# A change to a kernel

A Trainium2 kernel in raw Bass. Each change is traced through the code before it is run; then its result is given, and at the end why.

## The kernel

This version passes the check below. Parts that the changes do not touch are left out, as marked.

~~~python
from contextlib import ExitStack
import concourse.bass as bass
from concourse import mybir
P = 128
BANK = 512
ALU = mybir.AluOpType
ACT = mybir.ActivationFunctionType
AX = mybir.AxisListType
F32 = mybir.dt.float32
F16 = mybir.dt.float16
BF16 = mybir.dt.bfloat16
I32 = mybir.dt.int32
# ... lines 13 to 18 left out
H_SCALE = 8.0
ADJ_SCALE = 256.0
SUP_SCALE = 64.0
class Tile:
    def __init__(self, half, odd):
        self.half, self.odd = half, odd
        self.n = half * 2 + odd
        self.fixed = isinstance(half, int)
    def __add__(self, k):
        return Tile(self.half + (self.odd + k) // 2, (self.odd + k) % 2)
    def within(self, a, b):
        return not self.fixed or a <= self.n < b
def fixed(n):
    return Tile(n // 2, n % 2)
def over_tiles(eng, step, first, loop, tail, end):
    for n in range(first, loop):
        step(fixed(n))
    if tail > loop:
        with eng.Fori(loop // 2, tail // 2) as i:
            step(Tile(i, 0))
            step(Tile(i, 1))
    for n in range(tail, end):
        step(fixed(n))
def wait(eng, sem, count):
    if not isinstance(count, int) or count > 0:
        eng.wait_ge(sem, count)
# ... lines 45 to 55 stand in the diff
    LAST = N - (T - 1) * P
    assert D == BANK and T % 2 == 0 and T >= 12 and 96 < LAST < P
    with ExitStack() as ctx:
        def sb(name, shape, dt):
            return ctx.enter_context(nc.sbuf_tensor(name, shape, dt))
        NP = T * P
        mem = {
            "x1": sb("x1", [P, T, D], F32),
            "sup": sb("sup", [P, T * D], F32),
            "work": sb("work", [P, 4 * NP], F32),
            "ident": sb("ident", [P, P], F32),
# ... lines 67 to 97 stand in the diff
        def sem(name):
            return ctx.enter_context(nc.semaphore(name))
        x1, ident, ones, bias = mem["x1"], mem["ident"], mem["ones"], mem["bias"]
        rstd, nmr, rows_out, h, flag = mem["rstd"], mem["nmr"], mem["rows_out"], mem["h"], mem["flag"]
        sup = [mem["sup"][:, k * T * D // 2:(k + 1) * T * D // 2].bitcast(F16)
               .rearrange("p (t d) -> p t d", d=D) for k in range(2)]
        sup_hi, sup_lo = sup
        work = mem["work"]
        adj_raw = [work[:, k * NP:(k + 1) * NP] for k in range(2)]
# ... lines 107 to 114 stand in the diff
        hT_lo = mem["hT"][:, 2 * D:4 * D].rearrange("p (k d) -> p k d", k=2)
        bn6 = sb("bn6", [P, 2, 6], F32)
        mv = sb("mv", [P, 2, 2], F32)
        ve = sb("ve", [P, 2], F32)
# ... lines 119 to 132 stand in the diff
        blank = sem("blank")
        ident_done = sem("ident_done")
        ones_done = sem("ones_done")
        w_hi_done = sem("w_hi_done")
        w_lo_done = sem("w_lo_done")
        linked = sem("linked")
        var_done = sem("var_done")
        root_done = sem("root_done")
        stat_done = sem("stat_done")
        h_done = sem("h_done")
        hT_done = sem("hT_done")
        hhi_done = sem("hhi_done")
        hlo_done = sem("hlo_done")
        sup_done = sem("sup_done")
# ... lines 147 to 155 stand in the diff
        h2_done = sem("h2_done")
        rows_done = sem("rows_done")
        row_ones = sem("row_ones")
# ... lines 159 to 171 stand in the diff
            load_x(fixed(0))
            load_x(fixed(1))
            sp.dma_start(w_raw, w0.rearrange("(c p) n -> p c n", p=P)).then_inc(w_in, 16)
# ... lines 175 to 198 stand in the diff
        @block.gpsimd
        def _(pool):
            nc.gpsimd.memset(ident[:], 0.0).then_inc(blank, 1)
            pool.wait_ge(blank, 1)
            nc.gpsimd.affine_select(out=ident[:], in_=ident[:], compare_op=ALU.not_equal, fill=1.0, base=0,
                                    pattern=[[-1, P]], channel_multiplier=1).then_inc(ident_done, 1)
            pool.wait_ge(bias_in, 16)
            def add_bias(t):
                pool.wait_ge(h_done, t.n + 1)
                nc.gpsimd.tensor_tensor(x1[:, t.n, :], x1[:, t.n, :], bias[:], ALU.add).then_inc(bias_added, 1)
            def add_rows(t):
# ... lines 210 to 215 stand in the diff
        def _(act):
            def root(n, count):
                act.wait_ge(var_done, count)
                nc.scalar.activation(sd[:, 0:n], ve[:, 0:n], ACT.Sqrt).then_inc(root_done, 1)
            def normalize(t):
                act.wait_ge(stat_done, t.half + 1)
                wait(act, hT_done, t.n - 1)
                nc.scalar.activation(h[:, t.odd, :], x1[:, t.n, :], ACT.Relu, bias=nmr[:, bass.ds(t.n, 1)],
                                     scale=rstd[:, bass.ds(t.n, 1)]).then_inc(h_done, 1)
# ... lines 225 to 256 stand in the diff
                nc.scalar.activation(rows_out[:, t.odd, :], x1[:, t.n, :], ACT.Relu,
# ... lines 258 to 271 stand in the diff
        def _(dve):
            def link(ins, count):
                ins.then_inc(linked, 1)
                dve.wait_ge(linked, count)
            def hold():
                nc.vector.memset(held[:], 0.0)
            def statistics(first, n, base):
                hold()
                for k in range(n):
                    ins = nc.vector.bn_stats(bn6[:, k, :], x1[:, first.n + k, :])
                link(ins, base + 1)
                hold()
                for k in range(n):
                    ins = nc.vector.bn_aggr(mv[:, k, :], bn6[:, k, :])
                link(ins, base + 2)
                nc.vector.tensor_scalar(ve[:, 0:n], mv[:, 0:n, 1], EPS, None, ALU.add).then_inc(var_done, 1)
            def scales(first, n, base, count):
                dve.wait_ge(root_done, count)
                link(nc.vector.reciprocal(r0[:, 0:n], sd[:, 0:n]), base + 3)
                link(nc.vector.tensor_tensor(r1[:, 0:n], r0[:, 0:n], r0[:, 0:n], ALU.mult), base + 4)
                link(nc.vector.tensor_tensor(r1[:, 0:n], r1[:, 0:n], ve[:, 0:n], ALU.mult), base + 5)
                link(nc.vector.tensor_scalar(r1[:, 0:n], r1[:, 0:n], -0.5, 1.5, ALU.mult, ALU.add), base + 6)
                link(nc.vector.tensor_tensor(rstd[:, bass.ds(first.n, n)], r0[:, 0:n], r1[:, 0:n], ALU.mult),
                     base + 7)
                nc.vector.scalar_tensor_tensor(out=nmr[:, bass.ds(first.n, n)], in0=mv[:, 0:n, 0], scalar=-1.0,
                                               in1=rstd[:, bass.ds(first.n, n)], op0=ALU.mult,
                                               op1=ALU.mult).then_inc(stat_done, 1)
            LINKS = 7
            nc.vector.memset(x1[96:P, T - 1, :], 0.0)
            for k in range(2):
                ins = nc.vector.memset(adj_raw[k][:, N:NP], 0.0)
            ins.then_inc(padded, 1)
# ... lines 304 to 374 stand in the diff
        @block.tensor
        def _(pe):
            def transpose_h(t):
                pe.wait_ge(h_done, t.n + 1)
                wait(pe, hlo_done, t.n - 1)
                for c in range(C):
                    mm = nc.tensor.transpose(ps_hT[t.odd][:, c * P:(c + 1) * P], h[:, t.odd, c * P:(c + 1) * P],
                                             ident[:])
                mm.then_inc(hT_done, 1)
            def times_w(t):
                pe.wait_ge(hlo_done, t.n + 1)
# ... lines 386 to 417 stand in the diff
                if s.within(-1, T - 1):
                    transpose_h(s + 1)
                if s.fixed and s.n == 0:
# ... lines 421 to 442 stand in the diff
    NP = T * P
    LAST = N - (T - 1) * P
    DK = D // HEADS
    E = pairs.shape[0]
    EROWS = max(r for r in range(1, P + 1) if E % r == 0)
    ECOLS = E // EROWS
    COLS = [(c, min(BANK, NP - c)) for c in range(0, NP, BANK)]
    assert N * N < 1 << 24
    assert DK == 64
    with ExitStack() as ctx:
        def sb(name, shape, dt):
            return ctx.enter_context(nc.sbuf_tensor(name, shape, dt))
        def sem(name):
            return ctx.enter_context(nc.semaphore(name))
        x1, ident, ones = mem["x1"], mem["ident"], mem["ones"]
        rstd, nmr = mem["rstd"], mem["nmr"]
# ... lines 459 to 465 stand in the diff
        x1_tile = mem["h"][:, 1, :]
        h2T = mem["hT"][:, 0:2 * D].bitcast(F32)
        qT = mem["hT"][:, 2 * D:4 * D].bitcast(F32)
        wide = [x1[:].rearrange("p t d -> p (t d)")[:, k * NP:(k + 1) * NP] for k in range(4)]
        bias_of, scale_of, score, factor = wide
        off_diag = mem["bias"][:, 0:P]
        diag = mem["bias"][:, P:2 * P]
        meanT = mem["bias"][:, 2 * P:3 * P]
        bqT = sb("bqT", [P, C], F32)
        bkT = sb("bkT", [P, C], F32)
        pair_ids = sb("pair_ids", [EROWS, ECOLS, 2], I32)
        places = sb("places", [EROWS, ECOLS], U32)
        place = sb("place", [EROWS, 1], U32)
        held = sb("held_scatter", [P, 1], F32)
        top = sb("top", [P, 1], F32)
        minus_top = sb("minus_top", [P, 1], F32)
        total = sb("total", [P, 1], F32)
        share = sb("share", [P, 1], F32)
# ... lines 484 to 490 stand in the diff
        wT_done = sem("wT_done")
        wT_kept = sem("wT_kept")
        h2_made = sem("h2_made")
        h2_kept = sem("h2_kept")
        h2T_done = sem("h2T_done")
        h2T_kept = sem("h2T_kept")
# ... lines 497 to 508 left out
        qh_kept = sem("qh_kept")
# ... lines 510 to 515 left out
        exp_done = sem("exp_done")
        factor_done = sem("factor_done")
        meanT_done = sem("meanT_done")
        meanT_kept = sem("meanT_kept")
        mean_used = sem("mean_used")
# ... lines 521 to 526 stand in the diff
        def _(sp):
            sp.dma_start(pair_ids[:], pairs.rearrange("(p c) k -> p c k", p=EROWS)).then_inc(small_in, 16)
            for k in range(C):
                sp.dma_start(bqT[:, k:k + 1], bq.rearrange("(c p a) -> c p a", p=P, a=1)[k]).then_inc(small_in, 16)
                sp.dma_start(bkT[:, k:k + 1], bk.rearrange("(c p a) -> c p a", p=P, a=1)[k]).then_inc(small_in, 16)
            sp.dma_start(x1_dram[0:(T - 1) * P, :].rearrange("(t p) d -> p t d", p=P),
                         x1[:, 0:T - 1, :]).then_inc(x1_saved, 16)
            sp.dma_start(x1_dram[(T - 1) * P:N, :], x1[0:LAST, T - 1, :]).then_inc(x1_saved, 16)
            for n in range(2 * C):
                w = wk if n < C else wq
                wait(sp, wT_done, n)
                sp.dma_start(w_rows, w[(n % C) * P:(n % C + 1) * P, :]).then_inc(w_rows_in, 16)
            sp.wait_ge(wide_clear, 1)
            with sp.Fori(0, T - 1) as t:
                sp.dma_start(listed_rows[bass.ds(t * P, P), :], score[:, 0:N]).then_inc(zeros_stored, 16)
            sp.dma_start(listed_rows[(T - 1) * P:N, :], score[0:LAST, 0:N]).then_inc(zeros_stored, 16)
            sp.wait_ge(zeros_stored, 16 * T)
            sp.wait_ge(scattered, 16 * ECOLS)
            def tile(t, rows):
                wait(sp, result_done, t)
                for a, b in row_parts(rows):
                    at = bass.ds(t * P + a, b - a)
                    sp.dma_start(bias_of[a:b, 0:N], adj[at, :]).then_inc(tile_in, 16)
                    sp.dma_start(scale_of[a:b, 0:N], listed_rows[at, :]).then_inc(tile_in, 16)
                    sp.dma_start(x1_tile[a:b, :], x1_dram[at, :]).then_inc(tile_in, 16)
                sp.wait_ge(result_done, t + 1)
                for a, b in row_parts(rows):
                    sp.dma_start(out[bass.ds(t * P + a, b - a), :], result[a:b, :]).then_inc(result_stored, 16)
# ... lines 555 to 558 left out
            sp.wait_ge(result_stored, 16 * (T - 1 + len(row_parts(LAST))))
        @block.gpsimd
        def _(pool):
# ... lines 562 to 564 left out
            for block_, fill in ((off_diag, 0.0), (diag, SELF_SCORE)):
                ins = nc.gpsimd.affine_select(out=block_, in_=block_, compare_op=ALU.not_equal, fill=fill, base=0,
                                              pattern=[[-1, P]], channel_multiplier=1)
            ins.then_inc(diag_done, 1)
            pool.wait_ge(places_done, 1)
            pool.wait_ge(zeros_stored, 16 * T)
            def scatter(j):
                wait(pool, scattered, j * 16)
                nc.gpsimd.tensor_copy(place[:], places[:, bass.ds(j, 1)]).then_inc(place_done, 1)
                pool.wait_ge(place_done, j + 1)
                nc.gpsimd.tensor_tensor(held[:], ones[:], ones[:], ALU.mult)
                nc.gpsimd.indirect_dma_start(out=listed_dram, in_=ones[0:EROWS, :], in_offset=None,
                                             out_offset=bass.IndirectOffsetOnAxis(ap=place[:], axis=0)
# ... lines 578 to 583 left out
        def _(act):
            def make_h2(t):
                wait(act, h2T_done, t)
                wait(act, h2_kept, t)
                nc.scalar.activation(h2_tile, x1[:, t, :], ACT.Relu, bias=nmr[:, bass.ds(t, 1)],
                                     scale=rstd[:, bass.ds(t, 1)]).then_inc(h2_made, 1)
                act.wait_ge(h2_made, t + 1)
                nc.scalar.activation(h2[:, t, :], h2_tile, ACT.Copy).then_inc(h2_kept, 1)
# ... lines 592 to 594 left out
            def tile(t):
                act.wait_ge(qh_done, t)
                nc.scalar.activation(h2_tile, h2[:, t, :], ACT.Copy).then_inc(q_tile, 1)
                for head in range(HEADS):
                    act.wait_ge(top_done, t * HEADS + head + 1)
# ... lines 600 to 605 stand in the diff
        def _(dve):
            for n in range(2 * C):
# ... lines 608 to 621 stand in the diff
                                                  bkT[:, c:c + 1], None, ALU.add)
                ins.then_inc(k_kept, 1)
            keep_k(0)
            with dve.Fori(1, T) as t:
                keep_k(t)
            dve.wait_ge(x1_saved, 32)
            dve.wait_ge(h2_kept, T)
            nc.vector.memset(x1[:], 0.0).then_inc(wide_clear, 1)
# ... lines 630 to 632 left out
            def tile(t, loads):
                made = [0]
                def link(ins):
                    made[0] += 1
                    ins.then_inc(chain, 1)
# ... lines 638 to 644 stand in the diff
                    ins = nc.vector.tensor_scalar(qT[:, c * P:(c + 1) * P], ps_P[:, c * P:(c + 1) * P],
                                                  bqT[:, c:c + 1], None, ALU.add)
                ins.then_inc(q_kept, 1)
                dve.wait_ge(tile_in, loads)
                link(nc.vector.tensor_scalar(bias_of, bias_of, 1.0, None, ALU.is_equal))
                link(nc.vector.scalar_tensor_tensor(out=scale_of, in0=scale_of, scalar=float(DK) ** -0.5,
                                                    in1=bias_of, op0=ALU.mult, op1=ALU.mult))
                link(nc.vector.tensor_scalar(bias_of, bias_of, -1.0, MASKED, ALU.add, ALU.mult))
                here = bass.ds(t * P, P)
                nc.vector.tensor_tensor(scale_of[:, here], scale_of[:, here], off_diag, ALU.mult)
                link(nc.vector.tensor_tensor(bias_of[:, here], bias_of[:, here], off_diag, ALU.mult))
                link(nc.vector.tensor_tensor(bias_of[:, here], bias_of[:, here], diag, ALU.add))
# ... lines 657 to 663 stand in the diff
                    link(nc.vector.tensor_tensor(score, score, bias_of, ALU.add))
                    link(nc.vector.tensor_reduce(top[:], score, AX.X, ALU.max))
                    nc.vector.tensor_scalar(minus_top[:], top[:], -1.0, None, ALU.mult).then_inc(top_done, 1)
                    dve.wait_ge(exp_done, t * HEADS + head + 1)
                    link(nc.vector.reciprocal(share[:], total[:]))
                    link(nc.vector.tensor_scalar(share[:], share[:], 1.0 / HEADS, None, ALU.mult))
                    if head == 0:
                        ins = nc.vector.tensor_scalar(factor, score, share[:], None, ALU.mult)
                    else:
                        ins = nc.vector.scalar_tensor_tensor(out=factor, in0=score, scalar=share[:], in1=factor,
                                                             op0=ALU.mult, op1=ALU.add)
                    ins.then_inc(factor_done, 1)
                    dve.wait_ge(factor_done, t * HEADS + head + 1)
                for j in range(T):
                    dve.wait_ge(meanT_done, t * T + j + 1)
                    wait(dve, mean_used, t * T + j)
# ... lines 680 to 686 stand in the diff
            tile(T - 1, 16 * LOADS * (T - 1 + len(row_parts(LAST))))
        @block.tensor
        def _(pe):
            for n in range(2 * C):
                pe.wait_ge(w_rows_in, 16 * (n + 1))
                wait(pe, wT_kept, n)
                for c in range(C):
                    mm = nc.tensor.transpose(ps_T[:, c * P:(c + 1) * P], w_rows[:, c * P:(c + 1) * P], ident[:])
                mm.then_inc(wT_done, 1)
            pe.wait_ge(wT_kept, 2 * C)
            def transpose_h2(done):
                for c in range(C):
                    mm = nc.tensor.transpose(ps_T[:, c * P:(c + 1) * P], h2_tile[:, c * P:(c + 1) * P], ident[:])
                mm.then_inc(done, 1)
            def project(wT, done):
                for c in range(C):
                    for k in range(C):
                        mm = nc.tensor.matmul(ps_P[:, c * P:(c + 1) * P], wT[:, k, c * P:(c + 1) * P],
                                              h2T[:, k * P:(k + 1) * P], start=(k == 0), stop=(k == C - 1))
                mm.then_inc(done, 1)
            def keys(t):
                pe.wait_ge(h2_made, t + 1)
                wait(pe, h2T_kept, t)
                transpose_h2(h2T_done)
                pe.wait_ge(h2T_kept, t + 1)
                wait(pe, k_kept, t)
# ... lines 713 to 717 left out
            pe.wait_ge(h2_kept, T)
            def tile(t):
                pe.wait_ge(q_tile, t + 1)
                wait(pe, qh_kept, t)
                transpose_h2(qh_done)
                pe.wait_ge(qh_kept, t + 1)
                wait(pe, q_kept, t)
                project(wqT, q_done)
                pe.wait_ge(q_kept, t + 1)
                for head in range(HEADS):
# ... lines 728 to 734 stand in the diff
                    wait(pe, meanT_kept, t * T + j)
                    nc.tensor.transpose(ps_M[:, 0:P], factor[:, j * P:(j + 1) * P], ident[:]).then_inc(meanT_done, 1)
# ... lines 737 to 743 stand in the diff
                tile(t)
_INS = ['x', 'adj', 'L0_gnn_weight', 'L0_gnn_bias', 'L1_gnn_rel_pair_index', 'L1_gnn_Wq', 'L1_gnn_bq',
        'L1_gnn_Wk', 'L1_gnn_bk']
def kernel(**inputs):
    import numpy as _np
# ... lines 749 to 753 left out
    for name in _INS:
        a = _np.ascontiguousarray(inputs[name])
        arrays[f"in_{name}_dram"] = a
        args.append(nc.dram_tensor(f"in_{name}_dram", a.shape, _mybir.dt.from_np(a.dtype), kind="ExternalInput").ap())
    args.append(nc.dram_tensor("out_0_dram", inputs['x'].shape, _mybir.dt.float32, kind="ExternalOutput").ap())
# ... lines 759 to 761 left out
~~~

## The check

Each version is built for the chip and then run in the instruction-level simulator with its race detector on. The run must end, and the outputs must be finite and agree with the reference within bounds. A version can fail by a data race, a semaphore race, a deadlock, NaN or inf, wrong values, a read of memory that it has not written, or a refusal by the build. The simulator fills memory that was never written with NaN and refuses most reads of bytes that still belong to an earlier tile.

## Change 1, to the kernel above

~~~diff
--- before.py
+++ after.py
@@ -45,11 +45,6 @@
 def row_parts(rows):
     full = rows - rows % 16
     return [(a, b) for a, b in ((0, full), (full, rows)) if b > a]
-def groups_of(blocks):
-    n = -(-blocks // 4)
-    n += n % 2
-    sizes = [blocks // n + (k < blocks % n) for k in range(n)]
-    return [(sum(sizes[:k]), sizes[k]) for k in range(n)]
 def gnn_kernel(nc, x, adj, w0, b0, pairs, wq, bq, wk, bk, out):
     N, D = x.shape
     T = -(-N // P)
@@ -67,31 +62,28 @@
             "ones": sb("ones", [P, 1], F32),
             "rstd": sb("rstd", [P, T], F32),
             "nmr": sb("nmr", [P, T], F32),
-            "weights": sb("weights", [P, 8 * D], F32),
+            "halves": sb("halves", [P, NP], F32),
+            "weights": sb("weights", [P, 4 * D], F32),
             "rows_out": sb("rows_out", [P, 2, D], F32),
             "h": sb("h", [P, 2, D], F32),
             "hT": sb("hT", [P, 4 * D], F16),
             "bias": sb("bias", [P, D], F32),
             "flag": sb("flag", [1, 1], I32),
         }
-        banks = [ctx.enter_context(nc.psum_tensor(f"bank{k}", [P, BANK], F32)) for k in range(8)]
-        layer0_and_diagonal(nc, mem, banks, x, adj, w0, b0, out)
+        psum = ctx.enter_context(nc.psum_tensor("psum", [P, 8, BANK], F32))
+        layer0_and_diagonal(nc, mem, psum, x, adj, w0, b0, out)
         ones_found = nc.values_load(mem["flag"][0:1, 0:1], min_val=0, max_val=P * NP)
         with nc.If(ones_found > 0):
-            attention_layer(nc, mem, banks, adj, pairs, wq, bq, wk, bk, out)
-def layer0_and_diagonal(nc, mem, banks, x, adj, w0, b0, out):
+            attention_layer(nc, mem, psum, adj, pairs, wq, bq, wk, bk, out)
+def layer0_and_diagonal(nc, mem, psum, x, adj, w0, b0, out):
     N, D = x.shape
     C = D // P
     T = -(-N // P)
     NP = T * P
     LAST = N - (T - 1) * P
-    GROUPS = groups_of(T)
-    G = len(GROUPS)
-    FIRST, LOOP = -4, 2
-    TAIL = T - 6
-    EARLY = {}
-    for g in range(G):
-        EARLY.setdefault(TAIL + g * 6 // G, []).append(g)
+    HALVES = 2
+    S_STEPS = (-4, 2, T - 6, T + 1)
+    M_STEPS = (-1, 2, T - 4, T)
     with ExitStack() as ctx:
         def sb(name, shape, dt):
             return ctx.enter_context(nc.sbuf_tensor(name, shape, dt))
@@ -107,8 +99,10 @@
         at = [work[:, (2 + k) * NP:(3 + k) * NP].bitcast(F16) for k in range(2)]
         at_hi = [a[:, 0:NP] for a in at]
         at_lo = [a[:, NP:2 * NP] for a in at]
-        w_raw = mem["weights"][:, 0:C * D].rearrange("p (c d) -> p c d", c=C)
-        w_halves = mem["weights"][:, C * D:2 * C * D].bitcast(F16)
+        nat_hi, nat_lo = (mem["halves"][:, k * NP // 2:(k + 1) * NP // 2].bitcast(F16) for k in range(2))
+        w_raw = adj_raw[1][:, 0:C * D].rearrange("p (c d) -> p c d", c=C)
+        scaled0 = work[:, 3 * NP:4 * NP]
+        w_halves = mem["weights"][:].bitcast(F16)
         w_hi = w_halves[:, 0:C * D].rearrange("p (c d) -> p c d", c=C)
         w_lo = w_halves[:, C * D:2 * C * D].rearrange("p (c d) -> p c d", c=C)
         hT_hi = mem["hT"][:, 0:2 * D].rearrange("p (k d) -> p k d", k=2)
@@ -119,14 +113,16 @@
         sd = sb("sd", [P, 2], F32)
         r0 = sb("r0", [P, 2], F32)
         r1 = sb("r1", [P, 2], F32)
-        is_one = sb("is_one", [P, max(n for _, n in GROUPS) * P], BF16)
-        ones_seen = sb("ones_seen", [P, T * G], F32)
+        ones_seen = sb("ones_seen", [P, T * HALVES], F32)
         held = sb("held", [P, 1], F32)
         ones_of_row = sb("ones_of_row", [P, 1], F32)
-        ps_hT, ps_sup, ps_adj, ps_acc = banks[0:2], banks[2:4], banks[4:6], banks[6:8]
+        ps_hT, ps_sup, ps_acc = ([psum[:, b + k, :] for k in range(2)] for b in (0, 2, 4))
+        ps_flag = psum[0:1, 6, 0:1]
+        is_one = psum[:, 0:4, :].rearrange("p b n -> p (b n)")[:, 0:NP // HALVES]
         x_in = [sem(f"x_in{k}") for k in range(2)]
         adj_in = [sem(f"adj_in{k}") for k in range(2)]
         stored = [sem(f"stored{k}") for k in range(2)]
+        passed = sem("passed")
         w_in = sem("w_in")
         bias_in = sem("bias_in")
         padded = sem("padded")
@@ -147,9 +143,11 @@
         shi_done = sem("shi_done")
         slo_done = sem("slo_done")
         bias_added = sem("bias_added")
-        adjT_done = sem("adjT_done")
+        scaled0_done = sem("scaled0_done")
         ahi_done = sem("ahi_done")
         alo_done = sem("alo_done")
+        hiT_in = [sem(f"hiT_in{k}") for k in range(2)]
+        loT_in = [sem(f"loT_in{k}") for k in range(2)]
         counted = sem("counted")
         acc_done = sem("acc_done")
         x1_done = sem("x1_done")
@@ -159,13 +157,15 @@
         all_ones = sem("all_ones")
         flag_done = sem("flag_done")
         block = ctx.enter_context(nc.Block())
+        def last(t):
+            return t.fixed and t.n == T - 1
         def parts(t):
-            return row_parts(LAST if t.fixed and t.n == T - 1 else P)
+            return row_parts(LAST if last(t) else P)
         @block.sync
         def _(sp):
             def load_x(t):
                 wait(sp, x_in[t.odd], t.half * 16)
-                if t.fixed and t.n == T - 1:
+                if last(t):
                     sp.wait_ge(padded, 1)
                 for a, b in parts(t):
                     sp.dma_start(x1[a:b, t.n, :], x[bass.ds(t.n * P + a, b - a), :]).then_inc(x_in[t.odd], 16)
@@ -175,24 +175,35 @@
             sp.dma_start(bias[:], b0.rearrange("(a d) -> a d", a=1).broadcast_to([P, D])).then_inc(bias_in, 16)
             over_tiles(sp, load_x, 2, 2, T - 2, T)
             def load_adj(t):
-                wait(sp, adjT_done, (t.n - 1) * G)
-                wait(sp, counted, (t.n - 1) * G)
                 for a, b in parts(t):
                     sp.dma_start(adj_raw[t.odd][a:b, 0:N],
                                  adj[bass.ds(t.n * P + a, b - a), :]).then_inc(adj_in[t.odd], 16)
+            def transpose_adj(t):
+                wait(sp, acc_done, t.n - 1)
+                sp.sem_inc(passed, 1)
+                for made, halves, slots, landed in ((ahi_done, nat_hi, at_hi, hiT_in), (alo_done, nat_lo, at_lo, loT_in)):
+                    sp.wait_ge(made, t.n + 1)
+                    sp.sem_inc(passed, 1)
+                    sp.dma_start_transpose(slots[t.odd].rearrange("p (j i) -> p j i", i=P),
+                                           halves).then_inc(landed[t.odd], 16)
             def store(t):
                 sp.wait_ge(rows_done, t.n + 1)
                 for a, b in parts(t):
                     sp.dma_start(out[bass.ds(t.n * P + a, b - a), :],
                                  rows_out[a:b, t.odd, :]).then_inc(stored[t.odd], 16)
+            sp.wait_ge(padded, 1)
             load_adj(fixed(0))
+            sp.wait_ge(w_lo_done, 1)
             load_adj(fixed(1))
             def step(m):
-                if m.within(0, T - 2):
-                    load_adj(m + 2)
+                if m.within(-1, T - 1):
+                    transpose_adj(m + 1)
+                if m.within(-1, T - 3):
+                    sp.wait_ge(counted, (m.n + 2) * HALVES)
+                    load_adj(m + 3)
                 if m.within(1, T):
                     store(m + -1)
-            over_tiles(sp, step, 0, 2, T - 4, T)
+            over_tiles(sp, step, *M_STEPS)
             store(fixed(T - 1))
             sp.wait_ge(stored[0], 16 * (T // 2))
             sp.wait_ge(stored[1], 16 * (T // 2 - 1 + len(row_parts(LAST))))
@@ -210,6 +221,12 @@
                 pool.wait_ge(h2_done, t.n + 1)
                 nc.gpsimd.tensor_tensor(rows_out[:, t.odd, :], rows_out[:, t.odd, :], x1[:, t.n, :],
                                         ALU.add).then_inc(rows_done, 1)
+            pool.wait_ge(adj_in[0], 16)
+            nc.gpsimd.tensor_scalar(scaled0, adj_raw[0], ADJ_SCALE, None, ALU.mult).then_inc(scaled0_done, 1)
+            pool.wait_ge(scaled0_done, 1)
+            nc.gpsimd.tensor_copy(nat_hi, scaled0).then_inc(ahi_done, 1)
+            pool.wait_ge(ahi_done, 1)
+            nc.gpsimd.tensor_tensor(nat_lo, scaled0, nat_hi, ALU.subtract).then_inc(alo_done, 1)
             over_tiles(pool, add_bias, 0, 0, T, T)
             over_tiles(pool, add_rows, 0, 0, T, T)
         @block.scalar
@@ -225,32 +242,30 @@
             def h_high(t):
                 act.wait_ge(hT_done, t.n + 1)
                 wait(act, sup_done, t.n - 1)
-                nc.scalar.activation(hT_hi[:, t.odd, :], ps_hT[t.odd][:], ACT.Copy,
+                nc.scalar.activation(hT_hi[:, t.odd, :], ps_hT[t.odd], ACT.Copy,
                                      scale=H_SCALE).then_inc(hhi_done, 1)
             def sup_high(t):
                 act.wait_ge(sup_done, t.n + 1)
-                nc.scalar.activation(sup_hi[:, t.n, :], ps_sup[t.odd][:], ACT.Copy,
+                nc.scalar.activation(sup_hi[:, t.n, :], ps_sup[t.odd], ACT.Copy,
                                      scale=SUP_SCALE / (W_SCALE * H_SCALE)).then_inc(shi_done, 1)
-            def adj_high(t, g):
-                b, n = GROUPS[g]
-                act.wait_ge(adjT_done, t.n * G + g + 1)
-                nc.scalar.activation(at_hi[t.odd][:, b * P:(b + n) * P], ps_adj[g % 2][:, 0:n * P], ACT.Copy,
-                                     scale=ADJ_SCALE).then_inc(ahi_done, 1)
+            def adj_high(t):
+                act.wait_ge(adj_in[t.odd], 16 * (t.half + 1) if not last(t) else 16 * (t.half + len(parts(t))))
+                act.wait_ge(alo_done, t.n)
+                act.wait_ge(hiT_in[1 - t.odd], 16 * (t + 1).half)
+                nc.scalar.activation(nat_hi, adj_raw[t.odd], ACT.Copy, scale=ADJ_SCALE).then_inc(ahi_done, 1)
             def step(s):
-                if s.within(-2, T - 2):
-                    normalize(s + 2)
                 if s.within(-1, T - 1):
                     h_high(s + 1)
-                if s.within(0, T):
-                    sup_high(s)
+                if s.within(1, T + 1):
+                    sup_high(s + -1)
+                if s.within(-3, T - 3):
+                    normalize(s + 3)
                 if s.odd == 0 and s.within(-4, T - 4):
                     root(2, s.half + 3)
-                for g in EARLY.get(s.n, []) if s.fixed else []:
-                    adj_high(fixed(0), g)
-                if s.fixed and s.n == FIRST:
+                if s.fixed and s.n == -4:
                     act.wait_ge(w_in, 16)
                     nc.scalar.activation(w_hi, w_raw, ACT.Copy, scale=W_SCALE).then_inc(w_hi_done, 1)
-            over_tiles(act, step, FIRST, LOOP, TAIL, T)
+            over_tiles(act, step, *S_STEPS)
             def normalize_x1(t):
                 act.wait_ge(stat_done, T // 2 + t.n + 1)
                 wait(act, stored[t.odd], t.half * 16)
@@ -258,14 +273,12 @@
                                      bias=nmr[:, bass.ds(t.n, 1)],
                                      scale=rstd[:, bass.ds(t.n, 1)]).then_inc(h2_done, 1)
             def step2(m):
-                for g in range(G):
-                    if m.within(0, T - 1):
-                        adj_high(m + 1, g)
-                    if g == 1 and m.within(1, T):
-                        root(1, (m + -1).n + T // 2 + 1)
-                    if g == 3 and m.within(1, T):
-                        normalize_x1(m + -1)
-            over_tiles(act, step2, 0, 2, T - 2, T)
+                if m.within(1, T):
+                    root(1, (m + -1).n + T // 2 + 1)
+                    normalize_x1(m + -1)
+                if m.within(-1, T - 2):
+                    adj_high(m + 2)
+            over_tiles(act, step2, *M_STEPS)
             root(1, T + T // 2)
             normalize_x1(fixed(T - 1))
         @block.vector
@@ -304,71 +317,72 @@
             nc.vector.memset(ones[:], 1.0).then_inc(ones_done, 1)
             def h_low(t):
                 dve.wait_ge(hhi_done, t.n + 1)
-                nc.vector.scalar_tensor_tensor(out=hT_lo[:, t.odd, :], in0=ps_hT[t.odd][:], scalar=H_SCALE,
+                nc.vector.scalar_tensor_tensor(out=hT_lo[:, t.odd, :], in0=ps_hT[t.odd], scalar=H_SCALE,
                                                in1=hT_hi[:, t.odd, :], op0=ALU.mult,
                                                op1=ALU.subtract).then_inc(hlo_done, 1)
             def sup_low(t):
                 dve.wait_ge(shi_done, t.n + 1)
-                nc.vector.scalar_tensor_tensor(out=sup_lo[:, t.n, :], in0=ps_sup[t.odd][:],
+                nc.vector.scalar_tensor_tensor(out=sup_lo[:, t.n, :], in0=ps_sup[t.odd],
                                                scalar=SUP_SCALE / (W_SCALE * H_SCALE), in1=sup_hi[:, t.n, :],
                                                op0=ALU.mult, op1=ALU.subtract).then_inc(slo_done, 1)
-            def adj_low(t, g):
-                b, n = GROUPS[g]
-                dve.wait_ge(ahi_done, t.n * G + g + 1)
-                nc.vector.scalar_tensor_tensor(out=at_lo[t.odd][:, b * P:(b + n) * P], in0=ps_adj[g % 2][:, 0:n * P],
-                                               scalar=ADJ_SCALE, in1=at_hi[t.odd][:, b * P:(b + n) * P],
+            def adj_low(t):
+                dve.wait_ge(ahi_done, t.n + 1)
+                dve.wait_ge(loT_in[1 - t.odd], 16 * (t + 1).half)
+                nc.vector.scalar_tensor_tensor(out=nat_lo, in0=adj_raw[t.odd], scalar=ADJ_SCALE, in1=nat_hi,
                                                op0=ALU.mult, op1=ALU.subtract).then_inc(alo_done, 1)
-                wait(dve, counted, t.n * G + g)
-                nc.vector.tensor_scalar(is_one[:, 0:n * P], adj_raw[t.odd][:, b * P:(b + n) * P], 1.0, 0.0,
-                                        ALU.is_equal, ALU.add,
-                                        accum_out=ones_seen[:, bass.ds(t.n * G + g, 1)]).then_inc(counted, 1)
+            def count_ones(t):
+                for k in range(HALVES):
+                    wait(dve, counted, t.n * HALVES + k)
+                    nc.vector.tensor_scalar(is_one, adj_raw[t.odd][:, k * NP // 2:(k + 1) * NP // 2], 1.0, 0.0,
+                                            ALU.is_equal, ALU.add,
+                                            accum_out=ones_seen[:, bass.ds(t.n * HALVES + k, 1)]
+                                            ).then_inc(counted, 1)
             def step(s):
+                if s.within(-1, T - 1):
+                    h_low(s + 1)
+                if s.within(1, T + 1):
+                    sup_low(s + -1)
                 if s.odd == 0 and s.within(-4, T - 4):
                     pair = s + 4
                     dve.wait_ge(x_in[0], 16 * pair.half + 16)
                     dve.wait_ge(x_in[1], 16 * (pair.half + 1) if not (pair.fixed and pair.n == T - 2)
                                 else 16 * (pair.half + len(row_parts(LAST))))
                     statistics(pair, 2, pair.half * LINKS)
-                if s.within(-1, T - 1):
-                    h_low(s + 1)
-                if s.within(0, T):
-                    sup_low(s)
-                if s.odd == 1 and s.within(-3, T - 3):
-                    pair = s + 3
+                if s.odd == 0 and s.within(-4, T - 4):
                     scales(pair, 2, pair.half * LINKS, pair.half + 1)
-                for g in EARLY.get(s.n, []) if s.fixed else []:
-                    adj_low(fixed(0), g)
-                if s.fixed and s.n == FIRST:
+                if s.fixed and s.n == -4:
                     dve.wait_ge(w_hi_done, 1)
                     nc.vector.scalar_tensor_tensor(out=w_lo, in0=w_raw, scalar=W_SCALE, in1=w_hi, op0=ALU.mult,
                                                    op1=ALU.subtract).then_inc(w_lo_done, 1)
-            over_tiles(dve, step, FIRST, LOOP, TAIL, T)
+            over_tiles(dve, step, *S_STEPS)
             def links_before(t):
                 return (t.n + T // 2) * LINKS
             def finish(t):
                 dve.wait_ge(acc_done, t.n + 1)
-                nc.vector.scalar_tensor_tensor(out=x1[:, t.n, :], in0=ps_acc[t.odd][:],
+                nc.vector.scalar_tensor_tensor(out=x1[:, t.n, :], in0=ps_acc[t.odd],
                                                scalar=1.0 / (ADJ_SCALE * SUP_SCALE), in1=x1[:, t.n, :],
                                                op0=ALU.mult, op1=ALU.add).then_inc(x1_done, 1)
                 dve.wait_ge(x1_done, t.n + 1)
                 statistics(t, 1, links_before(t))
             dve.wait_ge(bias_added, T)
+            dve.wait_ge(slo_done, T)
             def step2(m):
-                for g in range(G):
-                    if m.within(0, T - 1):
-                        adj_low(m + 1, g)
-                    if g == 0 and m.within(1, T):
-                        finish(m + -1)
-                    if g == 2 and m.within(1, T):
-                        t = m + -1
-                        scales(t, 1, links_before(t), t.n + T // 2 + 1)
+                if m.within(1, T):
+                    t = m + -1
+                    finish(t)
+                    scales(t, 1, links_before(t), t.n + T // 2 + 1)
+                if m.fixed and m.n == -1:
+                    count_ones(fixed(0))
+                if m.within(-1, T - 2):
+                    adj_low(m + 2)
+                    count_ones(m + 2)
                 if m.fixed and m.n == T - 2:
-                    dve.wait_ge(counted, T * G)
+                    dve.wait_ge(counted, T * HALVES)
                     nc.vector.tensor_reduce(ones_of_row[:], ones_seen[:], AX.X, ALU.add).then_inc(row_ones, 1)
                 if m.fixed and m.n == T - 1:
                     dve.wait_ge(all_ones, 1)
-                    nc.vector.tensor_copy(flag[0:1, 0:1], ps_adj[0][0:1, 0:1]).then_inc(flag_done, 1)
-            over_tiles(dve, step2, 0, 2, T - 2, T)
+                    nc.vector.tensor_copy(flag[0:1, 0:1], ps_flag).then_inc(flag_done, 1)
+            over_tiles(dve, step2, *M_STEPS)
             t = fixed(T - 1)
             finish(t)
             scales(t, 1, links_before(t), T + T // 2)
@@ -386,32 +400,22 @@
                 wait(pe, slo_done, t.n - 1)
                 for c in range(C):
                     hi, lo = (v[:, t.odd, c * P:(c + 1) * P] for v in (hT_hi, hT_lo))
-                    nc.tensor.matmul(ps_sup[t.odd][:], hi, w_hi[:, c, :], start=(c == 0), stop=False)
-                    nc.tensor.matmul(ps_sup[t.odd][:], hi, w_lo[:, c, :], start=False, stop=False)
-                    mm = nc.tensor.matmul(ps_sup[t.odd][:], lo, w_hi[:, c, :], start=False, stop=(c == C - 1))
+                    nc.tensor.matmul(ps_sup[t.odd], hi, w_hi[:, c, :], start=(c == 0), stop=False)
+                    nc.tensor.matmul(ps_sup[t.odd], hi, w_lo[:, c, :], start=False, stop=False)
+                    mm = nc.tensor.matmul(ps_sup[t.odd], lo, w_hi[:, c, :], start=False, stop=(c == C - 1))
                 mm.then_inc(sup_done, 1)
-            def transpose_adj(t, g):
-                b, n = GROUPS[g]
-                if g == 0:
-                    tiles = t.half + 1 if not (t.fixed and t.n == T - 1) else t.half + len(row_parts(LAST))
-                    pe.wait_ge(adj_in[t.odd], tiles * 16)
-                wait(pe, alo_done, t.n * G + g - 1)
-                for k in range(n):
-                    mm = nc.tensor.transpose(ps_adj[g % 2][:, k * P:(k + 1) * P],
-                                             adj_raw[t.odd][:, (b + k) * P:(b + k + 1) * P], ident[:])
-                mm.then_inc(adjT_done, 1)
-            def times_support(t, g):
-                b, n = GROUPS[g]
-                if g == 0:
-                    wait(pe, x1_done, t.n - 1)
-                pe.wait_ge(alo_done, t.n * G + g + 1)
-                for j in range(b, b + n):
-                    hi, lo = (v[t.odd][:, j * P:(j + 1) * P] for v in (at_hi, at_lo))
-                    nc.tensor.matmul(ps_acc[t.odd][:], hi, sup_hi[:, j, :], start=(j == 0), stop=False)
-                    nc.tensor.matmul(ps_acc[t.odd][:], hi, sup_lo[:, j, :], start=False, stop=False)
-                    mm = nc.tensor.matmul(ps_acc[t.odd][:], lo, sup_hi[:, j, :], start=False, stop=(j == T - 1))
-                if g == G - 1:
-                    mm.then_inc(acc_done, 1)
+            def times_support(t):
+                wait(pe, x1_done, t.n - 1)
+                pe.wait_ge(hiT_in[t.odd], 16 * (t.half + 1))
+                for j in range(T):
+                    hi = at_hi[t.odd][:, j * P:(j + 1) * P]
+                    nc.tensor.matmul(ps_acc[t.odd], hi, sup_hi[:, j, :], start=(j == 0), stop=False)
+                    nc.tensor.matmul(ps_acc[t.odd], hi, sup_lo[:, j, :], start=False, stop=False)
+                pe.wait_ge(loT_in[t.odd], 16 * (t.half + 1))
+                for j in range(T):
+                    lo = at_lo[t.odd][:, j * P:(j + 1) * P]
+                    mm = nc.tensor.matmul(ps_acc[t.odd], lo, sup_hi[:, j, :], start=False, stop=(j == T - 1))
+                mm.then_inc(acc_done, 1)
             pe.wait_ge(ident_done, 1)
             pe.wait_ge(padded, 1)
             def step(s):
@@ -421,22 +425,17 @@
                     pe.wait_ge(w_lo_done, 1)
                 if s.within(0, T):
                     times_w(s)
-                for g in EARLY.get(s.n, []) if s.fixed else []:
-                    transpose_adj(fixed(0), g)
-            over_tiles(pe, step, FIRST, LOOP, TAIL, T)
+            over_tiles(pe, step, *S_STEPS)
             pe.wait_ge(slo_done, T)
             def step2(m):
-                for g in range(G):
-                    if m.within(0, T - 1):
-                        transpose_adj(m + 1, g)
-                    times_support(m, g)
-                    if g == 0 and m.fixed and m.n == T - 1:
-                        pe.wait_ge(ones_done, 1)
-                        pe.wait_ge(row_ones, 1)
-                        nc.tensor.matmul(ps_adj[0][0:1, 0:1], ones_of_row[:], ones[:], start=True,
-                                         stop=True).then_inc(all_ones, 1)
-            over_tiles(pe, step2, 0, 2, T - 2, T)
-def attention_layer(nc, mem, banks, adj, pairs, wq, bq, wk, bk, out):
+                if m.within(0, T):
+                    times_support(m)
+                if m.fixed and m.n == T - 2:
+                    pe.wait_ge(ones_done, 1)
+                    pe.wait_ge(row_ones, 1)
+                    nc.tensor.matmul(ps_flag, ones_of_row[:], ones[:], start=True, stop=True).then_inc(all_ones, 1)
+            over_tiles(pe, step2, *M_STEPS)
+def attention_layer(nc, mem, psum, adj, pairs, wq, bq, wk, bk, out):
     N, D = out.shape
     C = D // P
     T = -(-N // P)
@@ -459,7 +458,7 @@
         h2 = mem["sup"][:].rearrange("p (t d) -> p t d", d=D)
         kT = mem["work"][:].rearrange("p (c n) -> p c n", c=C)
         wkT = mem["weights"][:, 0:C * D].rearrange("p (c d) -> p c d", c=C)
-        wqT = mem["weights"][:, C * D:2 * C * D].rearrange("p (c d) -> p c d", c=C)
+        wqT = mem["halves"][:, 0:C * D].rearrange("p (c d) -> p c d", c=C)
         w_rows = mem["rows_out"][:, 0, :]
         result = mem["rows_out"][:, 1, :]
         h2_tile = mem["h"][:, 0, :]
@@ -484,7 +483,8 @@
         x1_dram = nc.dram_tensor("x1_rows", [N, D], F32).ap()
         listed_dram = nc.dram_tensor("listed_pairs", [N * N, 1], F32).ap()
         listed_rows = listed_dram.rearrange("(r c) a -> r (c a)", c=N)
-        ps_T, ps_P, ps_S, ps_M, ps_O = banks[0], banks[1], banks[2:4], banks[4], banks[5]
+        ps_T, ps_P, ps_M, ps_O = (psum[:, b, :] for b in (0, 1, 4, 5))
+        ps_S = [psum[:, 2 + k, :] for k in range(2)]
         small_in = sem("small_in")
         x1_saved = sem("x1_saved")
         w_rows_in = sem("w_rows_in")
@@ -521,6 +521,8 @@
         product_done = sem("product_done")
         result_done = sem("result_done")
         result_stored = sem("result_stored")
+        def dots(head, k):
+            return ps_S[(head * len(COLS) + k) % 2]
         LOADS = 3
         block = ctx.enter_context(nc.Block())
         @block.sync
@@ -600,6 +602,7 @@
                     nc.scalar.activation(score[:, :], score[:, :], ACT.Exp, bias=minus_top[:], scale=1.0,
                                          accum_out=total[:]).then_inc(exp_done, 1)
             act.wait_ge(h2T_done, T)
+            act.wait_ge(h2_kept, T)
             with act.Fori(0, T) as t:
                 tile(t)
         @block.vector
@@ -608,14 +611,14 @@
                 dve.wait_ge(wT_done, n + 1)
                 wT, oc = (wkT, n) if n < C else (wqT, n - C)
                 nc.vector.tensor_copy(wT[:, :, oc * P:(oc + 1) * P],
-                                      ps_T[:].rearrange("p (c n) -> p c n", c=C)).then_inc(wT_kept, 1)
+                                      ps_T.rearrange("p (c n) -> p c n", c=C)).then_inc(wT_kept, 1)
             dve.wait_ge(small_in, 16 * (1 + 2 * C))
             nc.vector.scalar_tensor_tensor(out=places[:], in0=pair_ids[:, :, 0], scalar=float(N),
                                            in1=pair_ids[:, :, 1], op0=ALU.mult, op1=ALU.add).then_inc(places_done, 1)
             def keep_k(t):
                 dve.wait_ge(h2T_done, t + 1)
                 wait(dve, k_done, t)
-                nc.vector.tensor_copy(h2T, ps_T[:]).then_inc(h2T_kept, 1)
+                nc.vector.tensor_copy(h2T, ps_T).then_inc(h2T_kept, 1)
                 dve.wait_ge(k_done, t + 1)
                 for c in range(C):
                     ins = nc.vector.tensor_scalar(kT[:, c, bass.ds(t * P, P)], ps_P[:, c * P:(c + 1) * P],
@@ -638,7 +641,7 @@
                     dve.wait_ge(chain, t * LINKS + made[0])
                 dve.wait_ge(qh_done, t + 1)
                 wait(dve, q_done, t)
-                nc.vector.tensor_copy(h2T, ps_T[:]).then_inc(qh_kept, 1)
+                nc.vector.tensor_copy(h2T, ps_T).then_inc(qh_kept, 1)
                 dve.wait_ge(q_done, t + 1)
                 wait(dve, dots_done, t * HEADS * len(COLS))
                 for c in range(C):
@@ -657,7 +660,7 @@
                 for head in range(HEADS):
                     for k, (c, n) in enumerate(COLS):
                         dve.wait_ge(dots_done, (t * HEADS + head) * len(COLS) + k + 1)
-                        ins = nc.vector.tensor_tensor(score[:, c:c + n], ps_S[k % 2][:, 0:n], scale_of[:, c:c + n],
+                        ins = nc.vector.tensor_tensor(score[:, c:c + n], dots(head, k)[:, 0:n], scale_of[:, c:c + n],
                                                       ALU.mult)
                         ins.then_inc(dots_used, 1)
                     dve.wait_ge(dots_used, (t * HEADS + head + 1) * len(COLS))
@@ -680,7 +683,7 @@
                     nc.vector.tensor_copy(meanT, ps_M[:, 0:P]).then_inc(meanT_kept, 1)
                 dve.wait_ge(mean_used, (t + 1) * T)
                 wait(dve, result_stored, t * 16)
-                nc.vector.tensor_tensor(result, ps_O[:], x1_tile, ALU.add).then_inc(result_done, 1)
+                nc.vector.tensor_tensor(result, ps_O, x1_tile, ALU.add).then_inc(result_done, 1)
             tile(0, 16 * LOADS)
             with dve.Fori(1, T - 1) as t:
                 tile(t, (t + 1) * 16 * LOADS)
@@ -728,7 +731,7 @@
                     c, lanes = head * DK // P, slice(head * DK % P, head * DK % P + DK)
                     for k, (col, n) in enumerate(COLS):
                         wait(pe, dots_used, (t * HEADS + head) * len(COLS) + k - 1)
-                        nc.tensor.matmul(ps_S[k % 2][:, 0:n], qT[lanes, c * P:(c + 1) * P],
+                        nc.tensor.matmul(dots(head, k)[:, 0:n], qT[lanes, c * P:(c + 1) * P],
                                          kT[lanes, c, col:col + n], start=True, stop=True).then_inc(dots_done, 1)
                 pe.wait_ge(factor_done, (t + 1) * HEADS)
                 for j in range(T):
@@ -737,7 +740,7 @@
                     pe.wait_ge(meanT_kept, t * T + j + 1)
                     if j == 0:
                         wait(pe, result_done, t)
-                    mm = nc.tensor.matmul(ps_O[:], meanT, h2[:, j, :], start=(j == 0), stop=(j == T - 1))
+                    mm = nc.tensor.matmul(ps_O, meanT, h2[:, j, :], start=(j == 0), stop=(j == T - 1))
                     mm.then_inc(mean_used, 1)
             tile(0)
             with pe.Fori(1, T) as t:
~~~

### Trace

1. Hunks in order.
- `groups_of` is removed.
- `mem` gains `halves` [P, NP] F32; `weights` shrinks from 8D to 4D; eight bank tensors become one `psum` [P, 8, BANK]. `GROUPS`/`EARLY` give way to `HALVES`, `S_STEPS`, `M_STEPS`.
- `w_raw` moves to `adj_raw[1]`, `scaled0` to `work[3NP:4NP]`, `is_one` to PSUM banks 0-3, `ps_flag` to bank 6, `ps_acc` to banks 4-5.
- Semaphores: `adjT_done` leaves; `passed`, `scaled0_done`, `hiT_in`, `loT_in` enter.
- Sync: new load order, and DMA transposes of `nat_hi`, `nat_lo`. Pool: splits adj tile 0. Scalar, Vector: split natural-layout tiles; steps reordered. PE: adj transposes removed; `times_support` in two passes.
- Attention: `psum` slices, `wqT` in `halves`, `dots()`, one wait on `h2_kept`.

2. Space and shapes. `halves` adds 4·NP = 512T bytes; `weights` gives back 8192 and `is_one` about 1 KiB. N is not printed, so no total can be formed. `w_raw` and `wqT` take C·D = 2048 columns of NP-wide regions, so NP must be at least 2048. `is_one` needs NP/2 ≤ 2048, and `N * N < 1 << 24` keeps N under 4096, so that one holds. New `weights` is 4D = 2048 F32, exactly w_hi plus w_lo, or `wkT`.

3. Does the `w_raw` DMA meet the padding? DVE clears `adj_raw[k][:, N:NP]`, and the `w_in` DMA is issued before `sp.wait_ge(padded, 1)`. They touch only if N < 2048, that is T = 16 exactly. The `dots` repair matters only where `len(COLS)` is odd, which suggests a T other than 16, though it does not prove one. This stays a small risk.

4. Life of `w_raw`. ACT reads it for `w_hi` after `w_in`; DVE reads it for `w_lo` after `w_hi_done`. `load_adj(fixed(1))` follows `sp.wait_ge(w_lo_done, 1)`. Could that wait stall? All x loads are already issued, and DVE step -4 needs only `x_in`, `root_done` 1 (ACT step -4) and `w_hi_done`. Closed.

5. First phase, `S_STEPS` = -4..T. At s = -4 DVE does statistics and scales for pair 0, and ACT does `root(2, 1)`. At s = -3 ACT `normalize(0)` needs stat_done 1. At s = -2 ACT does `normalize(1)`, then `root(2, 2)`; DVE scales pair 1 in that step. At s = -1 `normalize(2)` needs stat_done 2, which is present.
Middle step s = 4: PE `transpose_h(5)` needs h_done 6 (ACT step 2) and hlo_done 4 (DVE step 2). PE `times_w(4)` needs hlo_done 5 (DVE step 3) and slo_done 3 (`sup_low(2)`, DVE step 3). ACT `h_high(5)` needs hT_done 6 from PE step 4 and sup_done 4 from PE step 3. `sup_high(3)` needs sup_done 4; `normalize(7)` needs hT_done 6 and stat_done 4 (pair tile 6, DVE step 2). No cycle.
Last step s = T does only `sup_high(T-1)` and `sup_low(T-1)`. Link counts stay consecutive, base+1..2 then base+3..7.

6. Adj tile 0. Pool waits `adj_in[0]` 16, and the load itself was issued after `padded`, so the pad columns are ordered too. It writes `scaled0`, waits, writes `nat_hi` (ahi_done 1), waits, writes `nat_lo` (alo_done 1). GpSimd touches SBUF only. Is `scaled0` overwritten early, being `at[1]`? The tile 1 transpose needs ahi_done 2, and ACT `adj_high(1)` waits `alo_done` 1. Closed.

7. Reuse of `nat_hi` and `nat_lo`. `adj_high(t)` waits `alo_done` t, so DVE (Pool for t = 1) has read the old hi, and `hiT_in[1 - t.odd]` at 16·(t+1).half. For t = 1 that is slot 0 at 16; for t = 2 slot 1 at 16; for t = 3 slot 0 at 32, counting tiles 0 and 2. `adj_low` mirrors this with `loT_in`. For the last tile, `adj_in[1]` must reach 16·(T/2−1+parts), counting both parts.

8. Reuse of `adj_raw`. SP at m loads tile m+3 after counted ≥ 2(m+2), meaning tile m+1 is counted; alo_done m+2 was already waited in `transpose_adj(m + 1)`, so the lo read and, through ahi_done, the hi read are over. At m = -1, counted 2 means tile 0. DVE `count_ones(0)` has no wait on `adj_in[0]`; is the read ordered? `dve.wait_ge(bias_added, T)` comes from Pool, whose add_bias follows its wait on `adj_in[0]`. Closed. Loads cover tiles 2..T-1; T-1 arises at fixed m = T-4, so its partial rows are recognised.

9. The transposes. F16, 128 partitions, NP a multiple of 128, SBUF destination, issued from SP: the Trainium skill's DMA page allows 2-byte types on HWDGE. Its warning about two transposing streams is not met, since all are issued from SP. It also asks 32-byte SBUF alignment; `halves` follows small tensors and the allocator's padding is not shown, so this remains a risk. The destination `(j i)` view gives block j, partition p, column i, which is the layout `times_support` reads. `passed` is never waited on, so its increments cannot meet a wait.

10. Reuse of `at`: `transpose_adj(t)` waits `acc_done` t−1, so tile t−2's matmuls are over. PE waits hiT 16·(half+1) before the hi pass and loT before the lo pass. start at j = 0 of the first pass and stop at the last lo give one accumulation group per bank.

11. Second-phase deadlock test at step m = 4. SP transposes tile 5: acc_done 4 (PE step 3), ahi_done 6 (ACT step 3), alo_done 6 (DVE step 3); it then loads tile 7 on counted 12 (DVE step 3) and stores tile 3 on rows_done 4. That needs ACT step 4 `normalize_x1(3)`, which precedes `adj_high(6)` in ACT's order. ACT `root` needs DVE `finish(3)`, which needs acc_done 4. ACT `adj_high(6)` needs hiT of tile 5, issued by SP before its store. No loop of waits appears.
At the end, DVE at T-2 waits counted 2T (tile T-1 counted at m = T-3) and gives row_ones; PE at T-2 then gives all_ones; DVE copies at T-1.

12. PSUM. `is_one` is FP32, so the PSUM page's rule on narrow writes from VectorE is met. It crosses banks 0-3 while PE writes 4, 5 and 6. Are the old users of 0-3 gone? `dve.wait_ge(slo_done, T)` covers `sup_low`, hence `sup_high`, all `times_w` and, through hlo_done, the hT banks. Successive writes of `is_one` wait on `counted`. The flag read follows all_ones.

13. Attention. `dots` alternates over head·len+k, matching the wait `... + k - 1` for odd or even len; with eight heads the parity repeats each t. `ps_S` is banks 2-3; the other slices match the old banks. `wqT` in `halves` is written by DVE before PE reads it, and `nat` use is over by then.

14. Weighing. No ordering, count or value fault follows from the printed lines. What remains is unseen: N, which decides the region sizes and step 3, and the alignment of `halves`. The riskiest new access is `is_one` across four former matmul banks, closed by `dve.wait_ge(slo_done, T)`; next is the `nat_hi` rewrite, closed by `alo_done` and `hiT_in`. A pass is the likelier outcome.

Verdict before the run: it passes the check (chance of passing: 77 in 100).

### Result

The version passed the check.

## Why change 1 passed

A near version failed with a semaphore race:

~~~text
SemaphoreRace: DVE (I-726) waits for semaphore $101 x_in1 >= 208, which can be met by SP (I-101) (incremented it to 208) and also by SP (I-102) (incremented it to 224): on hardware the wait may pass after either.
~~~

From that version to this one:

~~~diff
--- before.py
+++ after.py
@@ -83,5 +83,5 @@
     LAST = N - (T - 1) * P
     HALVES = 2
-    S_STEPS = (-4, 2, T - 4, T + 1)
+    S_STEPS = (-4, 2, T - 6, T + 1)
     M_STEPS = (-1, 2, T - 4, T)
     with ExitStack() as ctx:
@@ -251,4 +251,5 @@
             def adj_high(t):
                 act.wait_ge(adj_in[t.odd], 16 * (t.half + 1) if not last(t) else 16 * (t.half + len(parts(t))))
+                act.wait_ge(alo_done, t.n)
                 act.wait_ge(hiT_in[1 - t.odd], 16 * (t + 1).half)
                 nc.scalar.activation(nat_hi, adj_raw[t.odd], ACT.Copy, scale=ADJ_SCALE).then_inc(ahi_done, 1)
@@ -365,4 +366,5 @@
                 statistics(t, 1, links_before(t))
             dve.wait_ge(bias_added, T)
+            dve.wait_ge(slo_done, T)
             def step2(m):
                 if m.within(1, T):
~~~

It holds because every tile whose load has two parts is waited for in unrolled code. `load_x` for the last tile issues two DMAs on `x_in[1]`, each adding 16, so its wait must be for the full count.

DVE's `step` picks that count only when `pair.fixed and pair.n == T - 2`. With `S_STEPS = (-4, 2, T - 6, T + 1)` the loop's last even step is T-8, pair T-4. Step T-6 is unrolled, its pair is T-2, and the wait becomes `16 * (pair.half + len(row_parts(LAST)))`.

In the near version the loop ran to T-4. Step T-6 was then inside `Fori`, `pair.fixed` was false, and the wait stayed at `16 * (pair.half + 1)`. The message's 208 is 16·13, so T is 26; the two parts raise `x_in1` to 208 and 224, and either can meet the wait. The rule is in the message; the Trainium skill's DMA page gives the reason, that DMAs in flight sharing a semaphore can fill each other's count.

The old kernel had `TAIL = T - 6` as protection. The added waits on `alo_done` and `slo_done` order the rewrite of the `nat_hi` buffer and the PSUM scratch; the message shows nothing about removing them (not run).

The trace in hindsight. The forecast was right. The deciding place was missed, however: step 5 ran `S_STEPS` by hand at step 4 and at T but did not test where the loop ends against the `x_in[1]` wait of pair T-2, and step 4 named `x_in` without its counts. Steps 7 and 8 did make that check for `adj_in`, and steps 7 and 12 closed the risks behind the two added waits.

With T = 26 from the message, NP is 3328 and N is over 3296, so the doubt of step 3 is gone: `w_raw` ends at column 2048, before the padding. Step 2's regions are large enough, and the build took the space. Step 9's alignment rested on unseen allocation; it passed the check, while a chip run is not shown.

To carry over. When a loop's unrolled tail moves, check that every step whose look-ahead (here `s + 4`) reaches a tile loaded in two DMAs is still unrolled, so that its wait asks for the full semaphore count.
